# A change to a kernel

A Trainium2 kernel in raw Bass. Each change is traced through the code before it is run; then its result is given, and at the end why.

## The inputs

From the reference program:

~~~python
kernel_name = 'mk_gnn_preln_d1_gnn_r8_e1dc40'
_drawn_inputs = setup_inputs
def setup_inputs(seed: int=0):
    np.random.seed(seed)
    _w = jnp.asarray
    def _rec_inputs():
        import jax
        import jax.numpy as jnp
        _gk = jax.random.key(seed)
        x = -0.000202 + 1 * jax.random.normal(jax.random.fold_in(_gk, 1), (12500, 128), jnp.float32)
        src = jax.random.randint(jax.random.fold_in(_gk, 2), (200000,), 0, 12500, jnp.int32)
        dst = jax.random.randint(jax.random.fold_in(_gk, 3), (200000,), 0, 12500, jnp.int32)
        _o = jnp.argsort(dst, stable=True)
        src = src[_o]
        dst = dst[_o]
        edge_attr_128 = -8.16379e-05 + 0.999858 * jax.random.normal(jax.random.fold_in(_gk, 12), (200000, 128), jnp.float32)
        edge_weight = jax.random.uniform(jax.random.fold_in(_gk, 13), (200000,), jnp.float32, 0.0, 0.999998)
        return (x, src, dst, edge_attr_128, edge_weight)
    x, src, dst, edge_attr_128, edge_weight = _rec_inputs()
    def _L0_gnn_setup():
        import jax, jax.numpy as jnp
        import numpy as np
        N_NODES = 6250
        N_EDGES = 100000
        D = 128
        EPS = 1e-12
        key = jax.random.key(seed)
        ks = jax.random.split(key, 12)
        s = 1.0 / np.sqrt(D)
        return {'node_features': jax.random.normal(ks[0], (N_NODES, D), jnp.float32), 'edge_features': jax.random.normal(ks[1], (N_EDGES, D), jnp.float32), 'src': jax.random.randint(ks[2], (N_EDGES,), 0, N_NODES, jnp.int32), 'dst': jax.random.randint(ks[3], (N_EDGES,), 0, N_NODES, jnp.int32), 'edge_weight_raw': jax.random.uniform(ks[4], (N_EDGES,), jnp.float32), 'W_pool': jax.random.normal(ks[5], (D, D), jnp.float32) * s, 'b_pool': jnp.zeros((D,), jnp.float32), 'W1_self': jax.random.normal(ks[6], (D, D), jnp.float32) * s, 'W1_neigh': jax.random.normal(ks[7], (D, D), jnp.float32) * s, 'b1': jnp.zeros((D,), jnp.float32), 'W2_self': jax.random.normal(ks[8], (D, D), jnp.float32) * s, 'W2_neigh': jax.random.normal(ks[9], (D, D), jnp.float32) * s, 'b2': jnp.zeros((D,), jnp.float32)}
    _L0_gnn_all = _L0_gnn_setup()
    _L0_gnn_in = {k: v for k, v in _L0_gnn_all.items() if k in ('W_pool', 'b_pool', 'W1_self', 'W1_neigh', 'b1', 'W2_self', 'W2_neigh', 'b2')}
    del _L0_gnn_all
    return {'x': x, 'src': src, 'dst': dst, 'edge_attr_128': edge_attr_128, 'edge_weight': edge_weight, 'L0_gnn_W_pool': _L0_gnn_in['W_pool'], 'L0_gnn_b_pool': _L0_gnn_in['b_pool'], 'L0_gnn_W1_self': _L0_gnn_in['W1_self'], 'L0_gnn_W1_neigh': _L0_gnn_in['W1_neigh'], 'L0_gnn_b1': _L0_gnn_in['b1'], 'L0_gnn_W2_self': _L0_gnn_in['W2_self'], 'L0_gnn_W2_neigh': _L0_gnn_in['W2_neigh'], 'L0_gnn_b2': _L0_gnn_in['b2']}
def setup_inputs(seed=0):
    import zlib
    import numpy as np
    out = dict(_drawn_inputs(seed))
    spreads = {'L0_gnn_b_pool': (0.0, 0.8), 'L0_gnn_b1': (0.0, 0.8), 'L0_gnn_b2': (0.0, 0.1)}
    factors = {'edge_weight': 8.0, 'L0_gnn_W_pool': 8.0, 'L0_gnn_W1_neigh': 8.0, 'L0_gnn_W2_neigh': 8.0}
    for name, (base, spread) in spreads.items():
        noise = np.random.default_rng([zlib.crc32(name.encode()), seed]).standard_normal(out[name].shape)
        drawn = base * np.exp(spread * noise) if base else spread * noise
        out[name] = jnp.asarray(drawn.astype(out[name].dtype))
    for name, factor in factors.items():
        out[name] = (out[name] * factor).astype(out[name].dtype)
    return out
~~~

## The kernel

This version passes the check below. Parts that the changes do not touch are left out, as marked.

~~~python
from contextlib import ExitStack
import concourse.bass as bass
from concourse import mybir
P = 128
D = 128
N = 12500
E = 200000
NT = 98
NP = NT * P
TS = 1563
EP = TS * P
T = 16
NB = (TS + T - 1) // T
GT = 4
NGR = (NT + GT - 1) // GT
NG = 16
NX = 16
NS = 3
RW = D + 1
NRS = 3
# ... lines 21 to 31 stand in the diff
K1 = len(Q1) * NJ
# ... lines 33 to 40 stand in the diff
PICKS = {(phase, t + j * n // NJ): [] for phase, t, n in QUADS for j in range(NJ)}
# ... lines 42 to 77 stand in the diff
    return XAT[t] if t in XAT else K + AT[t]
# ... lines 79 to 84 left out
I32 = mybir.dt.int32
TWO = 0x40000000
U8 = mybir.dt.uint8
def tiles_of(g):
    if g >= NGR:
        return range(NGR * GT + (g - NGR) * GT, NGR * GT + (g - NGR + 1) * GT)
    return range(g * GT, min(g * GT + GT, NT))
# ... lines 92 to 102 stand in the diff
    return (OWN_FIRST + OWN_EACH * (g + 1)) // T + 1
def build(nc, x, src, srcq, srcr, dstx, ew, w_pool, b_pool, w1s, w1n, b1, w2s, w2n, b2, out):
    feat = nc.dram_tensor("feat_tab", (NP, D), F32).ap()
# ... lines 106 to 111 stand in the diff
        def sb(name, shape, dt=F32):
            return ctx.enter_context(nc.sbuf_tensor(name, shape, dt))
        def ps(name, shape, dt=F32):
            return ctx.enter_context(nc.psum_tensor(name, shape, dt))
        def sem(name):
            return ctx.enter_context(nc.semaphore(name))
        A = sb("A", [P, NT, D])
        AB = A[:, :, :].rearrange("p n d -> p (n d)").bitcast(BF16).rearrange("p (n k d) -> p n k d", k=2, d=D)
# ... lines 120 to 123 left out
        S = sb("S", [P, NS, T, RW])
        S2 = S[:, :, :, :].rearrange("p n t d -> p n (t d)")[:, :, 0:T * D].rearrange("p n (t d) -> p n t d", d=D)
        SR = (S, S2)
        TMP = S[:, NS - 1, :, :].rearrange("p t d -> p (t d)")[:, 0:TS]
# ... lines 128 to 143 stand in the diff
        WS = sb("WS", [P, TS])
        HL = sb("HL", [P, TS + 1])
        HB = HL[:, :].bitcast(BF16)[:, 0:TS]
# ... lines 147 to 152 stand in the diff
            for k in shape:
# ... lines 154 to 158 left out
        NR = part(NRS, GT, RW)
        NTT = part(2, GT, P)
        RST = part(3, GT, D)
        X = part(3, GT, D)
# ... lines 163 to 166 left out
        nident = sb("nident", [P, P], BF16)
        kcode = sb("kcode", [P, NJ])
# ... lines 169 to 171 left out
        F = sb("F", [P, 3, GT, D])
# ... lines 173 to 180 stand in the diff
        qi = sb("qi", [P, 1], I32)
# ... lines 182 to 193 left out
        iot = scr[:, :].bitcast(I32)
# ... lines 195 to 201 left out
        deg = sb("deg", [P, NT])
# ... lines 203 to 213 left out
        ki = rn[:, :].bitcast(I32)
        pT = [ps(f"pT{i}", [P, GT, P]) for i in range(2)]
        pM = [ps(f"pM{i}", [P, GT, D]) for i in range(2)]
# ... lines 217 to 223 stand in the diff
        s_srcx = sem("s_srcx")
# ... lines 225 to 238 left out
        s_fst = [sem(f"s_fst{i}") for i in range(3)]
# ... lines 240 to 249 left out
        s_mul = sem("s_mul")
# ... lines 251 to 257 left out
        s_oh = sem("s_oh")
        s_hist = sem("s_hist")
        s_hc = sem("s_hc")
        s_cum = sem("s_cum")
        s_e = sem("s_e")
        s_rp = sem("s_rp")
        s_rc = sem("s_rc")
# ... lines 265 to 275 left out
        s_rst = sem("s_rst")
# ... lines 277 to 284 left out
        s_qc = sem("s_qc")
        s_x2 = [sem(f"s_xx{i}") for i in range(3)]
        s_y = sem("s_y")
        s_si = [sem(f"s_si{i}") for i in range(2)]
# ... lines 289 to 295 stand in the diff
        s_qs = sem("s_qs")
        s_sp = sem("s_sp")
        s_sd = sem("s_sd")
        s_ring = [sem(f"s_ring{i}") for i in range(3)]
        s_os = [sem(f"s_os{i}") for i in range(3)]
        s_ost = [sem(f"s_ost{i}") for i in range(3)]
        def rows(tab, g):
            n = len(tiles_of(g))
            return tab[g * GT * P:(g * GT + n) * P, :].rearrange("(j p) d -> p j d", p=P)
        def uses(slot, n, of):
            return len(range(slot, of, n))
# ... lines 307 to 334 stand in the diff
            return A[:, g * GT:g * GT + len(tiles_of(g)), :]
        def in_quad(bank, n):
            return bank[:, 0:n * P].rearrange("p (k n) -> p k n", k=n)
# ... lines 338 to 348 left out
        def row_offsets(eng, k, p, name):
            regs = [eng.alloc_register(f"{name}{k}_{p + r}") for r in range(RL)]
            eng.load(regs, IX[k:k + 1, p:p + RL])
            return regs
# ... lines 353 to 357 left out
        def _(sp):
# ... lines 359 to 362 left out
            for i, n in enumerate(LOADS):
# ... lines 364 to 366 left out
                if i == 1:
                    sp.dma_start(W[:, 0, :], w_pool).then_inc(s_w, 16)
                    sp.dma_start(BB[:, :], b_pool.rearrange("(a d) -> a d", a=1).to_broadcast([P, D])).then_inc(s_bb, 16)
                if i == 3:
                    sp.dma_start(SRC[:, K:TS], src[:, K:TS]).then_inc(s_src, 16)
                    sp.dma_start(CUR[:, :], dstx[1:EP + 1].rearrange("(p t) -> p t", p=P)).then_inc(s_dst, 16)
                    sp.dma_start(PRV[:, :], dstx[0:EP].rearrange("(p t) -> p t", p=P)).then_inc(s_dst, 16)
# ... lines 374 to 381 stand in the diff
                sp.wait_ge(s_feat, g + 1)
                sp.dma_start(rows(feat, g), F[:, g % 3, 0:len(tiles_of(g)), :]).then_inc(s_fst[g % 3], 16)
            sp.wait_ge(s_qe, 1)
# ... lines 385 to 393 stand in the diff
                for r in range(RL):
                    p = i * RL + r
                    fetch_row(sp, GR[p:p + 1, k % NGS, :], phase, ahead[r], s_row[k % NGS])
            def store_blocks(phase):
# ... lines 398 to 401 left out
                load_chunk(phase, 0)
# ... lines 403 to 427 stand in the diff
                        sp.wait_ge(s_wc, b + 1)
                    sp.dma_start(tab[:, r[0]:r[-1] + 1, :], SR[phase][:, b % NS, 0:len(r), 0:w])\
                        .then_inc(s_sst[b % NS], 16)
            def load_nodes(g):
                if g >= 3:
                    sp.wait_ge(s_qt, g - 2)
                sp.dma_start(RST[:, g % 3, 0:len(tiles_of(g)), :], rows(htab, g)).then_inc(s_ring[g % 3], 16)
            def store_own(g):
                sp.wait_ge(s_qc, g + 1)
                sp.dma_start(rows(owntab, g), F[:, g % 3, 0:len(tiles_of(g)), :]).then_inc(s_os[g % 3], 16)
# ... lines 438 to 469 stand in the diff
                load_own(g)
            for g in range(NGR):
                sp.wait_ge(s_y, g + 1)
                sp.dma_start(rows(out, g), F[:, g % 3, 0:len(tiles_of(g)), :]).then_inc(s_ost[g % 3], 16)
# ... lines 474 to 540 left out
        def _(act):
# ... lines 542 to 556 left out
            for i in range(NGR + 3):
# ... lines 558 to 563 left out
                if i == 13:
                    act.wait_ge(s_m, 1)
# ... lines 566 to 573 stand in the diff
                    if p % RL == 0:
                        ahead[:] = row_offsets(act, len(RAT) + k, p, "arow")
                    fetch_row(act, GA[p:p + 1, k % NGS, :], phase, ahead[p % RL], s_arow[k % NGS])
            def multiply(phase, t):
# ... lines 578 to 597 left out
                if t % 4 == 0 and (phase or t >= 8):
                    act.wait_ge(s_cmb, phase * TS + max(t - 4, 0))
                act.activation(scaled(t), v, ACT.Copy, scale=EW[:, t:t + 1]).then_inc(s_mul, 1)
                if (phase, t) in TAKEN:
# ... lines 602 to 608 stand in the diff
            all_done(act, s_fst, NGR)
            for b in range(NB):
# ... lines 611 to 615 left out
                if b >= NS:
                    arrived(act, s_sst, b - NS)
                act.activation(S[:, b % NS, 0:len(r), D], WS[:, r[0]:r[-1] + 1], ACT.Copy).then_inc(s_wc, 1)
# ... lines 619 to 626 stand in the diff
                    normalise(NGR + b - 2)
                if 0 <= b - 5 < NGX - NGR:
                    rectify(NGR + b - 5)
            for g in range(NGR):
                r = tiles_of(g)
                act.wait_ge(s_rst, g + 1)
                for j in r:
                    ins = act.activation(F[:, g % 3, j % GT, :], RST[:, g % 3, j % GT, :], ACT.Square,
# ... lines 635 to 655 left out
        def _(dve):
            chain = [0]
            def link(ins):
                chain[0] += 1
                ins.then_inc(s_v, 1)
                dve.wait_ge(s_v, chain[0])
# ... lines 662 to 717 left out
            def prelude():
# ... lines 719 to 721 left out
                link(dve.tensor_scalar(WS[:, :], TMP[:, :], TMP[:, 0:1], None, ALU.is_equal, ALU.add,
                                       accum_out=cnt[:, :]))
# ... lines 724 to 732 stand in the diff
                dve.tensor_scalar(dg[:, 1, :], ident[:, :], TMP[:, TS - 1:TS], None, ALU.mult).then_inc(s_dg, 1)
# ... lines 734 to 738 left out
                link(dve.tensor_tensor_scan(cwx[:, 1:P + 1], abc[:, :], pC[:, P:2 * P], 0.0, ALU.mult, ALU.add))
# ... lines 740 to 745 stand in the diff
                b, i = t // T, t % T
# ... lines 747 to 750 left out
                elif i == 0 and phase:
                    dve.wait_ge(s_sst[b], 16 * uses(b, NS, NB))
# ... lines 753 to 759 left out
                if phase == 0:
                    ins = dve.scalar_tensor_tensor(out=o, in0=prev, scalar=C[:, t:t + 1], in1=g,
                                                   op0=ALU.add, op1=ALU.max)
                else:
                    ins = dve.scalar_tensor_tensor(out=o, in0=prev, scalar=M[:, t:t + 1], in1=g,
                                                   op0=ALU.mult, op1=ALU.add)
                ins.then_inc(s_cmb, 1)
            def one_hots(k):
                r = steps_of(k)
# ... lines 769 to 780 stand in the diff
                dve.wait_ge(s_hc, 1)
# ... lines 782 to 787 stand in the diff
                link(dve.scalar_tensor_tensor(out=ef[:, :], in0=inc[:, :], scalar=-1.0, in1=tot[:, :],
                                              op0=ALU.add, op1=ALU.subtract))
                link(dve.tensor_tensor(inc[:, :], ef[:, :], pC[:, 256:256 + NT], ALU.add))
                dve.tensor_scalar(eidx[:, :], inc[:, :], 0.0, None, ALU.max).then_inc(s_e, 1)
            def carry(phase):
                w = (abc, cbc)[phase == 0]
                dve.wait_ge(s_lt, phase + 1)
                dve.tensor_tensor_scan(CX[:, 1:P + 1], w[:, :], pC[:, 0:P], 0.0,
                                       (ALU.mult, ALU.add)[phase == 0],
                                       (ALU.add, ALU.max)[phase == 0]).then_inc(s_cx, 1)
# ... lines 798 to 800 left out
                dve.wait_ge(s_fg, 16 * (phase + 1))
# ... lines 802 to 841 stand in the diff
                if i == 0 and b == H0:
                    dve.wait_ge(s_hl, 1)
# ... lines 844 to 851 stand in the diff
                    stats(NGR + b - 1)
# ... lines 853 to 856 left out
            for b in range(NB):
                for t in steps_of(b):
                    combine(0, t)
                    for u, j in PICKS.get((0, t), ()):
# ... lines 861 to 867 stand in the diff
                for j in r:
# ... lines 869 to 873 left out
            def copy_rows(phase, g):
                n = len(tiles_of(g))
# ... lines 876 to 886 stand in the diff
                                                   op0=ALU.mult, op1=ALU.add)
                return ins
            for i in range(NGR + 1):
                if i >= 1:
# ... lines 891 to 893 left out
                    add_scaled(0, g, RST[:, g % 3, :, :]).then_inc(s_rst, 1)
# ... lines 895 to 903 left out
            dve.wait_ge(s_b, 96)
# ... lines 905 to 911 stand in the diff
                    pick(u, j)
            carry(1)
            for i in range(NGR + 1):
                if i >= 1:
# ... lines 916 to 921 left out
                    dve.scalar_tensor_tensor(out=F[:, g % 3, 0:n, :], in0=pM[g % 2][:, 0:n, :], scalar=0.0,
                                             in1=X[:, g % 3, 0:n, :], op0=ALU.max,
                                             op1=ALU.add).then_inc(s_y, 1)
                if i < NGR:
# ... lines 926 to 936 stand in the diff
                    pe.wait_ge(s_h0, g - 1 if g < NGR else g)
                for j in tiles_of(g):
                    ins = pe.transpose(pT[bank(g)][:, j % GT, :], raw(g)[:, j % GT, :], ident[:, :])
                ins.then_inc(s_tp, 1)
            def pool_features(g):
# ... lines 942 to 944 left out
                for j in tiles_of(g):
                    ins = project(pM[bank(g)][:, j % GT, :], turned(g)[:, j % GT, :], 0)
# ... lines 947 to 954 left out
            pe.wait_ge(s_b, 96)
            def histogram(k):
# ... lines 957 to 963 stand in the diff
                pe.wait_ge(s_ac, u + 1)
# ... lines 965 to 1001 stand in the diff
                    pe.matmul(pC[:, P:2 * P], ones[:, :], dg[:, 1, :], start=True, stop=True).then_inc(s_bc, 1)
                if 0 <= b - 3 < NGX - NGR:
# ... lines 1004 to 1018 stand in the diff
                pe.transpose(pC[:, 0:P], SR[phase][:, last // T % NS, last % T, 0:D], ident[:, :]).then_inc(s_lt, 1)
                pe.wait_ge(s_cx, phase + 1)
                pe.transpose(pC[:, P:2 * P], CX[:, 0:P], ident[:, :]).then_inc(s_cp, 1)
            def node_stage(phase, read):
                for g in range(NGR):
                    k = phase * NGR + g
                    for j in tiles_of(g):
                        arrived(pe, s_n, j, phase * NT)
                        ins = pe.transpose(pT[g % 2][:, j % GT, :], NR[:, g % NRS, j % GT, 0:D], ident[:, :])
# ... lines 1028 to 1031 left out
                    for j in tiles_of(g):
                        ins = project(pM[g % 2][:, j % GT, :], NTT[:, g % 2, j % GT, :], (2, 4)[phase])
                    ins.then_inc(s_mm, 1)
            carry(0)
            node_stage(0, s_rst)
            pe.wait_ge(s_hn, NGR)
# ... lines 1038 to 1044 stand in the diff
                ins.then_inc(s_qt, 1)
            def project_own(g):
                pe.wait_ge(s_qh, g + 1)
                if g >= 1:
                    pe.wait_ge(s_qc, g)
                n = len(tiles_of(g))
# ... lines 1051 to 1067 stand in the diff
                    g = OWN[t + AHEAD]
# ... lines 1069 to 1089 left out
    srcq = np.stack([srcs[:, list(quad_steps(u))].T.reshape(-1) for u in range(QN)])
# ... lines 1091 to 1104 left out
~~~

## The check

Each version is built for the chip and then run in the instruction-level simulator with its race detector on. The run must end, and the outputs must be finite and agree with the reference within bounds. A version can fail by a data race, a semaphore race, a deadlock, NaN or inf, wrong values, a read of memory that it has not written, or a refusal by the build. The simulator fills memory that was never written with NaN and refuses most reads of bytes that still belong to an earlier tile. The race detector takes semaphore waits and drains, with what follows from them, as order. Queue order serves between TensorE's matmuls and transposes, except in the row-tile case below; on another engine it does not order a compute instruction's write after an earlier compute instruction's read, whatever the distance. It also counts as data races, when nothing orders them, two engines on one PSUM bank and 32-partition quadrant, reads included; two matmuls from different row tiles of one tiling mode into one bank and quadrant; and two Pool instructions in which different Q7 cores both read or both write the same 16 partitions, the cores being counted from each operand's start partition. A wait on an engine's compute instruction covers its earlier compute instructions. Most reads of SBUF or PSUM bytes last written under another tensor's name are refused, padding included.

## Change 1, to the kernel above

~~~diff
--- before.py
+++ after.py
@@ -21,11 +21,12 @@
 K = 88
 LOADS = [1, 1, 2, 4, 5, 6, 6]
 NGX = NGR + K // GT
-XAT = {320 + 6 * i: i for i in range(K)}
+XAT = {128 + 6 * i: i for i in range(K)}
 SEQ = [t for t in range(TS) if t not in XAT]
 NJ = NT // 2
 SPL = 76
-Q1 = [(0, T * 55 + 80 * i, 80) for i in range(8)]
+SPL1 = 160
+Q1 = [(0, 568 + 68 * i, 68) for i in range(14)]
 Q2 = [(1, SPL + 62 * i, 62) for i in range(22)]
 QUADS = Q1 + Q2
 QN = len(QUADS)
@@ -33,8 +34,9 @@
 NHOT = 4
 def quad_steps(u):
     phase, t, n = QUADS[u]
-    t = (t + n + (20, 25)[phase]) // 4 * 4
-    t += 4 * (t % 16 == 8)
+    t = (t + n + 25) // 4 * 4
+    while t % 16 == 8 or phase == 0 and any(t + i in XAT for i in range(4)):
+        t += 4
     return range(t, t + 4)
 def quad_mul(u):
     return QUADS[u][0] * TS + quad_steps(u)[-1] + 1
@@ -42,36 +44,42 @@
 for u, (phase, t, n) in enumerate(QUADS):
     for j in range(NJ):
         PICKS[phase, t + j * n // NJ].append((u, j))
-STARTS = {(phase, t // T): u for u, (phase, t, n) in enumerate(QUADS)}
-TAKEN = {(phase, t + n + (3, 7)[phase]): u for u, (phase, t, n) in enumerate(QUADS)}
-READ = {(phase, t + n + (7, 11)[phase]): u for u, (phase, t, n) in enumerate(QUADS)}
+SOURCES = {(phase, t // T - 3): u for u, (phase, t, n) in enumerate(QUADS)}
+TAKEN = {(phase, t + n + 7): u for u, (phase, t, n) in enumerate(QUADS)}
+READ = {(phase, t + n + 11): u for u, (phase, t, n) in enumerate(QUADS)}
 SPLIT = [(g, k) for r in range(0, NGR, 2) for k in range(3) for g in range(r, min(r + 2, NGR))]
 SPLIT_AT = {gk: n for n, gk in enumerate(SPLIT)}
 assert len(SPLIT) < SPL
+SPLIT_STEPS = {SPL1 + 4 * n: n for n in range(len(SPLIT))}
 PAT = {(QUADS[u][0], t): (u, i) for u in range(QN) for i, t in enumerate(quad_steps(u))}
 RL = 16
 CH = P // RL
 NGS = 2
-def chunk_block(c):
-    return 7 * c // 16
-def row_step(p):
-    return 2 * p // 3
-ROWT = [T * (chunk_block(CH * k + CH - 1) + 2) + 9 for k in range(27)]
-ROWA = [T * ((row_step(P * (m + 1)) + 8 + T - 1) // T) + 11 for m in range(17)]
-RAT = {(phase, t): phase * len(ROWT) + k for phase in range(2) for k, t in enumerate(ROWT)}
-AAT = {(phase, t): phase * len(ROWA) + m for phase in range(2) for m, t in enumerate(ROWA)}
-ROWORD = list(RAT)
-ROWORDA = list(AAT)
-NCH = CH * len(ROWT)
+STEPS = (SEQ, range(TS))
+PER = 6.9
+RATE = 1.4
+def chunk_block(phase, c):
+    return STEPS[phase][int(PER * c)] // T
+def row_block(phase, m):
+    return (STEPS[phase][int(P * (m + 1) / RATE)] + 8 + T - 1) // T
+ROWT = [(phase, T * (chunk_block(phase, CH * k + CH - 1) + 2) + 9) for phase in range(2) for k in range(26)]
+ROWA = [(phase, T * row_block(phase, m) + 11) for phase in range(2) for m in range((15, 16)[phase])]
+RAT = {pt: k for k, pt in enumerate(ROWT)}
+AAT = {pt: m for m, pt in enumerate(ROWA)}
+NRT = [len([1 for ph, t in ROWT if ph == phase]) for phase in range(2)]
+NRA = [len([1 for ph, t in ROWA if ph == phase]) for phase in range(2)]
+ROWORD = ROWT
+ROWORDA = ROWA
+ORDER = [{t: n for n, t in enumerate(steps)} for steps in STEPS]
 BYROW = {**RAT, **AAT}
 assert all(t < TS and t not in XAT and (phase, t) not in PAT for phase, t in BYROW)
 assert len(BYROW) == len(RAT) + len(AAT) <= P
 GORD = [(0, t) for t in SEQ if (0, t) not in PAT and (0, t) not in BYROW] + \
     [(1, t) for t in range(TS) if (1, t) not in PAT and (1, t) not in BYROW]
-LT = 8
 SLOT = {pt: n for n, pt in enumerate(GORD)}
 AT = {t: n for n, t in enumerate(SEQ)}
 H0 = 3
+HE = 92
 def slot_of(phase, t):
     return SLOT.get((phase, t))
 def column(t):
@@ -92,11 +100,16 @@
 def steps_of(b):
     return range(b * T, min(b * T + T, TS))
 def hist_of(b):
-    return [k for k in (2 * (b - H0), 2 * (b - H0) + 1) if 0 <= k < NB]
+    early = 2 * (30 - H0)
+    if b < 30:
+        return [k for k in (2 * (b - H0), 2 * (b - H0) + 1) if k >= 0]
+    return [k for k in range(early, NB) if 30 + (k - early) * (HE - 30) // (NB - early) == b]
 AHEAD = 16
 OWN_FIRST, OWN_EACH = 120, 57
 OWN = {OWN_FIRST + OWN_EACH * g: g for g in range(NGR + 1)}
 assert max(OWN) + AHEAD < TS and OWN_FIRST > len(SPLIT) + AHEAD
+def own_groups(b):
+    return [g for g in range(3 * b, 3 * b + 3) if 0 <= g < NGR]
 def own_load_block(g):
     return (OWN_FIRST + OWN_EACH * g - AHEAD) // T - 2
 def own_store_block(g):
@@ -106,6 +119,7 @@
     htab = nc.dram_tensor("h_tab", (NP, D), F32).ap()
     scan1 = nc.dram_tensor("scan1", (EP, RW), F32).ap()
     scan2 = nc.dram_tensor("scan2", (EP, D), F32).ap()
+    own1tab = nc.dram_tensor("own1_tab", (NP, D), F32).ap()
     owntab = nc.dram_tensor("own_tab", (NP, D), F32).ap()
     codes = nc.dram_tensor("codes", (QN, 8 * P), BF16).ap()
     with ExitStack() as ctx:
@@ -128,16 +142,10 @@
         SRC = sb("SRC", [P, TS], I32)
         nh, nl = T * NT, T * P
         CP = sb("CP", [P, nh + nl])
-        SI = CP[:, 0:8 * P].bitcast(I32).rearrange("p (k n) -> p k n", k=2)
-        SE = CP[:, 0:8 * P].bitcast(BF16).rearrange("p (k n) -> p k n", k=2)
-        OH = CP[:, 8 * P:24 * P].rearrange("p (k j n) -> p k j n", k=2, j=2)
-        HOT = CP[:, 8 * P:24 * P].bitcast(BF16).rearrange("p (k n) -> p k n", k=NHOT)
-        ROWS = CP[:, 24 * P:28 * P]
-        kc = sb("kc", [P, NT])
         CUR = CP[:, 0:TS].bitcast(I32)
         PRV = CP[:, nh:nh + TS].bitcast(I32)
-        HI = CP[:, 0:nh].bitcast(BF16).rearrange("p (k t n) -> p k t n", k=2, t=T)
-        LO = CP[:, nh:nh + nl].bitcast(BF16).rearrange("p (k t n) -> p k t n", k=2, t=T)
+        HI = CP[:, 0:nh].bitcast(BF16).rearrange("p (k n t) -> p k n t", k=4, t=8)
+        LO = CP[:, nh:nh + nl].bitcast(BF16).rearrange("p (k n t) -> p k n t", k=4, t=8)
         EW = sb("EW", [P, TS])
         M = sb("M", [P, TS])
         C = sb("C", [P, TS])
@@ -147,6 +155,11 @@
         LB = HL[:, :].bitcast(BF16)[:, TS + 1:2 * TS + 1]
         U = sb("U", [P, K * D])
         XR = U[:, :].rearrange("p (k d) -> p k d", d=D)
+        LO1 = U[:, 0:NT * P // 2].bitcast(BF16).rearrange("p (n d) -> p n d", d=D)
+        PB = (U[:, NT * P // 2:NT * P // 2 + 28 * P], CP[:, 0:28 * P])
+        SE = [v[:, 0:8 * P].rearrange("p (k n) -> p k n", k=2) for v in PB]
+        HOT = [v[:, 8 * P:24 * P].bitcast(BF16).rearrange("p (k n) -> p k n", k=NHOT) for v in PB]
+        ROWS = [v[:, 24 * P:28 * P] for v in PB]
         at = [0]
         def part(*shape):
             n = 1
@@ -173,8 +186,7 @@
         FR = sb("FR", [P, RW])
         CX = sb("CX", [P, P + 1])
         W = sb("W", [P, 5, D])
-        BR = sb("BR", [1, D])
-        BO = sb("BO", [P, D])
+        BO = [sb(f"BO{i}", [P, D]) for i in range(2)]
         ident = sb("ident", [P, P])
         upper = sb("upper", [P, P])
         ones = sb("ones", [P, P])
@@ -217,7 +229,6 @@
         pH = ps("pH", [P, 512])
         pR = [ps(f"pR{i}", [P, 512]) for i in range(2)]
         pC = ps("pC", [P, 512])
-        PH16 = pH[:, :].bitcast(BF16)
         s_w = sem("s_w")
         s_b = sem("s_b")
         s_bb = sem("s_bb")
@@ -289,7 +300,6 @@
         s_o2 = sem("s_o2")
         s_od = sem("s_od")
         s_ac = sem("s_ac")
-        s_ft = [sem(f"s_ft{i}") for i in range(K // LT + 1)]
         s_pq = sem("s_pq")
         s_qi = sem("s_qi")
         s_qe = sem("s_qe")
@@ -307,28 +317,31 @@
         def all_done(eng, sems, of, times=1):
             for i, s in enumerate(sems):
                 eng.wait_ge(s, 16 * uses(i, len(sems), of) * times)
-        def arrived(eng, sems, i, of=0):
+        def arrived(eng, sems, i, of=0, times=1):
             n = len(sems)
-            eng.wait_ge(sems[i % n], 16 * (uses(i % n, n, of) + i // n + 1))
-        iota_ps = pC[:, 384:512]
-        def table_tile(phase, j):
-            if phase:
-                return A[:, j, :]
-            return XR[:, j, :] if j < K else HL[:, (j - K) * D:(j - K + 1) * D]
+            eng.wait_ge(sems[i % n], 16 * (times * uses(i % n, n, of) + i // n + 1))
+        iota2 = pC[:, :].bitcast(BF16).rearrange("p (n t) -> p n t", t=8)
         def bank(g):
             return g % 2 if g < NGR else 0
-        def low_tile(j):
+        def low_tile(phase, j):
+            if phase == 0:
+                return LO1[:, j, :]
             return LOU[:, j, :] if j < LU else LOH[:, j - LU, :]
-        def third(g, k):
+        def third(phase, g, k):
             r = tiles_of(g)
             a, c = r[0], r[-1] + 1
             if k < 2:
                 return AB[:, a:c, k, :]
+            if phase == 0:
+                return LO1[:, a:c, :]
             return LOU[:, a:c, :] if c <= LU else LOH[:, a - LU:c - LU, :]
         def scaled(t):
             return (pT, pM)[t // 4 % 2][1][:, t % 4, :]
         def picked(u):
-            return (pM[0][:, :, :].rearrange("p a b -> p (a b)"), pC[:, :])[u % 2]
+            second = (pR[0], pC)[QUADS[u][0]]
+            return (pM[0][:, :, :].rearrange("p a b -> p (a b)"), second[:, :])[u % 2]
+        def sources(phase):
+            return (pR[1], pH)[phase][:, :]
         def raw(g):
             if g >= NGR:
                 return XR[:, (g - NGR) * GT:(g - NGR + 1) * GT, :]
@@ -374,8 +387,8 @@
                     sp.dma_start(EW[:, :], ew.rearrange("(p t) -> p t", p=P)).then_inc(s_ew, 16)
                     sp.dma_start(IX[:, :], srcr).then_inc(s_ixl, 16)
                     sp.dma_start(QX[0:QN, 4 * P:8 * P].bitcast(I32), srcq).then_inc(s_qi, 16)
-            sp.dma_start(BR[:, :], b1.rearrange("(a d) -> a d", a=1)).then_inc(s_b, 16)
-            sp.dma_start(BO[:, :], b2.rearrange("(a d) -> a d", a=1).to_broadcast([P, D])).then_inc(s_b, 16)
+            for i, b in enumerate((b1, b2)):
+                sp.dma_start(BO[i][:, :], b.rearrange("(a d) -> a d", a=1).to_broadcast([P, D])).then_inc(s_b, 16)
             for i, w in enumerate((w1s, w1n, w2s, w2n)):
                 sp.dma_start(W[:, i + 1, :], w).then_inc(s_b, 16)
             for g in range(NGR):
@@ -385,9 +398,9 @@
             sp.dma_start(codes, QB[0:QN, :]).then_inc(s_qs, 16)
             ahead = []
             def load_chunk(phase, c):
-                ahead[:] = row_offsets(sp, phase * len(ROWT) + c // CH, c % CH * RL, "row")
+                ahead[:] = row_offsets(sp, phase * NRT[0] + c // CH, c % CH * RL, "row")
             def fetch_chunk(phase, c):
-                k, i = phase * len(ROWT) + c // CH, c % CH
+                k, i = phase * NRT[0] + c // CH, c % CH
                 if i == 0 and k >= NGS:
                     ph, before = ROWORD[k - NGS]
                     sp.wait_ge(s_mul, ph * TS + before + 1)
@@ -403,25 +416,22 @@
                 all_done(sp, (s_fst, s_hst)[phase], NGR)
                 for b in range(NB):
                     r = steps_of(b)
-                    for i in range(K // LT + 1):
-                        if (phase, b) == (0, feat_block(i)):
-                            load_feat(i)
-                    if (phase, b) == (0, QUADS[0][1] // T - 2):
-                        load_sources(0)
-                        load_sources(1)
-                    v = STARTS.get((phase, b), 0) + 1
-                    if 2 <= v < QN:
-                        sp.wait_ge(s_o2, (v - 2) * NJ + 1)
-                        load_sources(v)
+                    if (phase, b) in SOURCES:
+                        load_sources(SOURCES[phase, b])
+                    if phase == 0:
+                        for g in own_groups(b - 1):
+                            store_own1(g)
+                        for g in own_groups(b - 3):
+                            load_feat(g)
                     if phase:
                         for g in range(NGR):
                             if b == own_load_block(g):
                                 load_nodes(g)
                             if b == own_store_block(g):
                                 store_own(g)
-                    for c in [c for c in range(NCH) if chunk_block(c) == b]:
+                    for c in [c for c in range(CH * NRT[phase]) if chunk_block(phase, c) == b]:
                         fetch_chunk(phase, c)
-                        if c + 1 < NCH:
+                        if c + 1 < CH * NRT[phase]:
                             load_chunk(phase, c + 1)
                     sp.wait_ge(s_cmb, phase * TS + r[-1] + 1)
                     if phase == 0:
@@ -438,32 +448,39 @@
             def load_own(g):
                 sp.dma_start(RST[:, g % 3, 0:len(tiles_of(g)), :], rows(owntab, g)).then_inc(s_ring[g % 3], 16)
             def load_sources(u):
-                if QUADS[u][0]:
-                    sp.dma_start(SE[:, u % 2, :], codes[u:u + 1, :].to_broadcast([P, 8 * P])).then_inc(s_si[u % 2], 16)
-                else:
-                    sp.dma_start(SI[:, u % 2, :], srcq[u:u + 1, :].to_broadcast([P, 4 * P])).then_inc(s_si[u % 2], 16)
-            def feat_block(i):
-                return (last_use(i) // T if i < K // LT else QUADS[0][1] // T - 3) + 1
-            def last_use(i):
-                return max(t for t, k in XAT.items() if k // LT == i)
-            def load_feat(i):
-                a, c = i * LT, (i * LT + LT if i < K // LT else NT)
-                if i == 0:
-                    all_done(sp, s_fst, NGR)
-                if i < K // LT:
-                    sp.wait_ge(s_mul, last_use(i) + 1)
-                    to = XR[:, a:c, :]
+                phase = QUADS[u][0]
+                if phase == 0:
+                    sp.wait_ge(s_mul, max(t for t, i in XAT.items() if i * D < NT * P // 2 + 8 * P) + 1)
                 else:
                     sp.wait_ge(s_hist, NB)
-                    to = HL[:, 0:(c - a) * D].rearrange("p (j d) -> p j d", d=D)
-                sp.dma_start(to, feat[a * P:c * P, :].rearrange("(j p) d -> p j d", p=P)).then_inc(s_ft[i], 16)
+                if u >= 2:
+                    sp.wait_ge(s_o2, (u - 2) * NJ + 1)
+                sp.dma_start(SE[phase][:, u % 2, :].bitcast(BF16), codes[u:u + 1, :].to_broadcast([P, 8 * P]))\
+                    .then_inc(s_si[u % 2], 16)
+            def store_own1(g):
+                sp.wait_ge(s_rc, g + 1)
+                sp.dma_start(rows(own1tab, g), raw(g)).then_inc(s_os[g % 3], 16)
+            def load_feat(g):
+                arrived(sp, s_os, g)
+                if g >= 3:
+                    arrived(sp, s_ring, g - 3)
+                sp.dma_start(raw(g), rows(feat, g)).then_inc(s_ring[g % 3], 16)
+            def load_own1(g):
+                if g >= 3:
+                    sp.wait_ge(s_rst, g - 2)
+                sp.dma_start(X[:, g % 3, 0:len(tiles_of(g)), :], rows(own1tab, g)).then_inc(s_ring[g % 3], 16)
             store_blocks(0)
+            sp.wait_ge(s_od, K1)
+            for g in range(3):
+                load_own1(g)
             for g in range(NGR):
                 sp.wait_ge(s_hn, g + 1)
                 sp.dma_start(rows(htab, g), A[:, g * GT:g * GT + len(tiles_of(g)), :])\
                     .then_inc(s_hst[g % 3], 16)
+                if g + 3 < NGR:
+                    load_own1(g + 3)
             store_blocks(1)
-            all_done(sp, s_os, NGR)
+            all_done(sp, s_os, NGR, 2)
             sp.wait_ge(s_qt, NGR)
             for g in range(3):
                 load_x(g)
@@ -566,8 +583,11 @@
                     act.activation(C[:, :], M[:, :], ACT.Identity, scale=-NEG, bias=neg[:, 0:1]).then_inc(s_c, 1)
             ahead = []
             def fetch_rows(phase, t):
-                for q in [q for q in range(3 * t // 2, 3 * (t + 1) // 2) if q < P * len(ROWA)]:
-                    k, p = phase * len(ROWA) + q // P, q % P
+                if t not in ORDER[phase]:
+                    return
+                n = ORDER[phase][t]
+                for q in [q for q in range(int(RATE * n), int(RATE * (n + 1))) if q < P * NRA[phase]]:
+                    k, p = phase * NRA[0] + q // P, q % P
                     if p == 0 and k >= NGS:
                         ph, before = ROWORDA[k - NGS]
                         act.wait_ge(s_mul, ph * TS + before + 1)
@@ -602,7 +622,7 @@
                     u = TAKEN[phase, t]
                     act.wait_ge(s_od, (u + 1) * NJ)
                     act.wait_ge(s_pq, u)
-                    act.activation(ROWS, picked(u), ACT.Copy).then_inc(s_ac, 1)
+                    act.activation(ROWS[phase], picked(u), ACT.Copy).then_inc(s_ac, 1)
             act.wait_ge(s_ew, 16)
             act.wait_ge(s_h0, NGR)
             act.wait_ge(s_ix, 1)
@@ -619,8 +639,6 @@
                 if b == 1:
                     act.activation(HB[:, :], PRV, ACT.Copy)
                     act.activation(LB[:, :], CUR, ACT.Copy).then_inc(s_hl, 1)
-                act.wait_ge(s_rp, b + 1)
-                act.activation(A[:, b, :], pR[b % 2][:, 0:D], ACT.Copy).then_inc(s_rc, 1)
                 if 0 <= b - 1 < NGX - NGR:
                     deviation(NGR + b - 1)
                 if 0 <= b - 2 < NGX - NGR:
@@ -724,9 +742,10 @@
                 link(dve.tensor_tensor(ac[:, :], eqf[:, :], M[:, 0:1], ALU.mult))
                 dve.tensor_tensor(q[:, :], qb[:, :], cnt[:, :], ALU.add).then_inc(s_q, 1)
                 link(dve.tensor_tensor_scan(TMP[:, :], M[:, :], EW[:, :], 0.0, ALU.mult, ALU.add))
-                dve.tensor_copy(iota_ps, iot[:, :])
+                again = S[:, 1, :, :].rearrange("p t d -> p (t d)")[:, 0:4 * P]
+                dve.tensor_copy(again.bitcast(BF16).rearrange("p (n t) -> p n t", t=8),
+                                iot[:, :].unsqueeze(2).to_broadcast([P, P, 8]))
                 dve.tensor_scalar(nident[:, :], ident[:, :], -1.0, None, ALU.mult)
-                dve.tensor_copy(kc[:, :], ki[:, :])
                 dve.tensor_scalar(kcode[:, :].bitcast(I32), ki[:, :].rearrange("p (j k) -> p j k", k=2)[:, :, 1],
                                   16, TWO, ALU.logical_shift_left, ALU.bitwise_or)
                 dve.tensor_scalar(dg[:, 0, :], ident[:, :], ac[:, 0:1], None, ALU.mult)
@@ -740,6 +759,7 @@
                 link(dve.tensor_tensor(scr[:, :], cwx[:, 0:P], ident[:, :], ALU.mult))
                 link(dve.tensor_reduce(cw1[:, :], scr[:, :], mybir.AxisListType.X, ALU.add))
                 dve.tensor_scalar(CUR[:, :], CUR[:, :], 127, None, ALU.bitwise_and)
+                link(dve.tensor_copy(pC[:, :], again))
                 dve.tensor_tensor_scan(WS[:, :], M[:, :], EW[:, :], cw1[:, 0:1], ALU.mult,
                                        ALU.add).then_inc(s_ws, 1)
             def combine(phase, t):
@@ -769,12 +789,15 @@
                 n = len(r)
                 if k >= 2:
                     dve.wait_ge(s_hist, k - 1)
-                c = slice(r[0], r[-1] + 1)
-                dve.tensor_tensor(HI[:, k % 2, 0:n, :], HB[:, c].unsqueeze(2).to_broadcast([P, n, NT]),
-                                  iota_ps[:, 0:NT].unsqueeze(1).to_broadcast([P, n, NT]), ALU.is_equal)
-                dve.tensor_tensor(LO[:, k % 2, 0:n, :], LB[:, c].unsqueeze(2).to_broadcast([P, n, P]),
-                                  iota_ps.unsqueeze(1).to_broadcast([P, n, P]),
-                                  ALU.is_equal).then_inc(s_oh, 1)
+                for h in range(0, n, 8):
+                    m = min(8, n - h)
+                    c = slice(r[0] + h, r[0] + h + m)
+                    v = 2 * (k % 2) + h // 8
+                    dve.tensor_tensor(HI[:, v, :, 0:m], HB[:, c].unsqueeze(1).to_broadcast([P, NT, m]),
+                                      iota2[:, 0:NT, 0:m], ALU.is_equal)
+                    ins = dve.tensor_tensor(LO[:, v, :, 0:m], LB[:, c].unsqueeze(1).to_broadcast([P, P, m]),
+                                            iota2[:, :, 0:m], ALU.is_equal)
+                ins.then_inc(s_oh, 1)
             def run_ends():
                 dve.wait_ge(s_hist, NB)
                 dve.tensor_copy(deg[:, :], pH[:, 0:NT]).then_inc(s_hc, 1)
@@ -782,6 +805,7 @@
                 dve.tensor_scalar(has[:, :], deg[:, :], 1.0, None, ALU.min)
                 link(dve.tensor_scalar(ef[:, :], deg[:, :], 1.0, None, ALU.max))
                 link(dve.reciprocal(rdeg[:, :], ef[:, :]))
+            def run_indices():
                 dve.wait_ge(s_cum, 1)
                 link(dve.tensor_copy(tot[:, :], pC[:, 0:NT]))
                 link(dve.tensor_tensor_scan(inc[:, :], ones[:, 0:NT], tot[:, :], 0.0, ALU.mult, ALU.add))
@@ -802,40 +826,33 @@
                 dve.tensor_tensor(FR[:, 0:D], FR[:, 0:D], scr[:, :],
                                   (ALU.add, ALU.max)[phase == 0]).then_inc(s_ff, 1)
             def pick(u, j):
-                k = u * NJ + j
-                if QUADS[u][0]:
-                    pick_split(u, j, k)
-                    return
+                phase, k = QUADS[u][0], u * NJ + j
                 if j == 0:
                     arrived(dve, s_si, u)
                     dve.wait_ge(s_o2, k)
-                    link(dve.tensor_copy(pH[:, :], SI[:, u % 2, :]))
-                if k >= 2:
-                    dve.wait_ge(s_od, k - 1)
-                dve.tensor_tensor(OH[:, k % 2, :, :], pH[:, :].unsqueeze(1).to_broadcast([P, 2, 4 * P]),
-                                  kc[:, 2 * j:2 * j + 2].unsqueeze(2).to_broadcast([P, 2, 4 * P]),
+                    link(dve.tensor_copy(sources(phase), SE[phase][:, u % 2, :]))
+                if k >= NHOT:
+                    dve.wait_ge(s_od, max(phase * K1, k - NHOT + 1))
+                dve.tensor_scalar(HOT[phase][:, k % NHOT, :], sources(phase).bitcast(BF16), kcode[:, j:j + 1], None,
                                   ALU.is_equal).then_inc(s_o2, 1)
-            def pick_split(u, j, k):
-                if j == 0:
-                    arrived(dve, s_si, u)
-                    dve.wait_ge(s_o2, k)
-                    link(dve.tensor_copy(pH[:, :], SI[:, u % 2, :].bitcast(F32)))
-                dve.wait_ge(s_od, max(K1, k - NHOT + 1))
-                dve.tensor_scalar(HOT[:, k % NHOT, :], PH16[:, :], kcode[:, j:j + 1], None,
-                                  ALU.is_equal).then_inc(s_o2, 1)
-            def split(n):
+            def split(phase, n):
                 g, k = SPLIT[n]
-                if n == 0:
+                if n == 0 and phase:
                     all_done(dve, s_hst, NGR)
-                dve.wait_ge(s_sp, n + 1)
-                dve.tensor_copy(third(g, k), in_quad(pR[g % 2], len(tiles_of(g)))).then_inc(s_sd, 1)
+                dve.wait_ge(s_sp, phase * len(SPLIT) + n + 1)
+                dve.tensor_copy(third(phase, g, k), in_quad(pR[g % 2], len(tiles_of(g)))).then_inc(s_sd, 1)
+            def add_own1(g):
+                dve.wait_ge(s_rp, g + 1)
+                n = len(tiles_of(g))
+                dve.tensor_tensor(raw(g), in_quad(pR[g % 2], n), BO[0][:, :].unsqueeze(1).to_broadcast([P, n, D]),
+                                  ALU.add).then_inc(s_rc, 1)
             def keep_own(g):
                 dve.wait_ge(s_qp, g + 1)
                 if g >= 3:
-                    arrived(dve, s_os, g - 3)
+                    arrived(dve, s_os, g - 3, NGR)
                 n = len(tiles_of(g))
                 dve.tensor_tensor(F[:, g % 3, 0:n, :], in_quad(pR[1], n),
-                                  BO[:, :].unsqueeze(1).to_broadcast([P, n, D]), ALU.add).then_inc(s_qc, 1)
+                                  BO[1][:, :].unsqueeze(1).to_broadcast([P, n, D]), ALU.add).then_inc(s_qc, 1)
             def beside(b, i):
                 if i == T - 1 and b == 0:
                     prelude()
@@ -844,8 +861,15 @@
                 for k in hist_of(b):
                     if i == (3, 11)[k % 2]:
                         one_hots(k)
-                if i == 0 and b == H0 + NB // 2 + 1:
+                if (b, i) == (HE + 1, 12):
                     run_ends()
+                if (b, i) == (HE + 2, 6):
+                    run_indices()
+                for n, g in enumerate(own_groups(b)):
+                    if i == 4 * n + 2:
+                        add_own1(g)
+                if T * b + i in SPLIT_STEPS:
+                    split(0, SPLIT_STEPS[T * b + i])
                 if i == 1 and 0 <= b - 2 < NGX - NGR:
                     scales(NGR + b - 2)
                 if i == 5 and 0 <= b - 1 < NGX - NGR:
@@ -861,7 +885,7 @@
                         pick(u, j)
                     beside(b, t % T)
             carry(0)
-            dve.wait_ge(s_rc, NB)
+            dve.wait_ge(s_od, K1)
             def node_scales(g):
                 r = tiles_of(g)
                 c = slice(r[0], r[-1] + 1)
@@ -876,11 +900,10 @@
                 dve.wait_ge(s_mt, phase * NGR + g + 1)
                 dve.tensor_copy(NTT[:, g % 2, 0:n, :], pT[g % 2][:, 0:n, :]).then_inc(s_nt, 1)
             def own_part(phase, j):
-                return RST[:, j // GT % 3, j % GT, :] if phase else A[:, j, :]
+                return (X, RST)[phase][:, j // GT % 3, j % GT, :]
             def add_scaled(phase, g, to):
                 dve.wait_ge(s_mm, phase * NGR + g + 1)
-                if phase:
-                    arrived(dve, s_ring, g, NGR)
+                arrived(dve, s_ring, g, NGR, (1, 3)[phase])
                 for j in tiles_of(g):
                     ins = dve.scalar_tensor_tensor(out=to[:, j % GT, :], in0=pM[g % 2][:, j % GT, :],
                                                    scalar=(sc1, sc2)[phase][:, j:j + 1], in1=own_part(phase, j),
@@ -905,7 +928,7 @@
             for t in range(TS):
                 combine(1, t)
                 if t < len(SPLIT):
-                    split(t)
+                    split(1, t)
                 if OWN.get(t, 0) >= 1:
                     keep_own(OWN[t] - 1)
                 for u, j in PICKS.get((1, t), ()):
@@ -926,11 +949,8 @@
                     copy_rows(1, i)
         @block.tensor
         def _(pe):
-            def project(o, lhs, w, biased=False):
-                ins = pe.matmul(o, lhs, W[:, w, :], start=True, stop=not biased)
-                if biased:
-                    ins = pe.matmul(o, ones[0:1, :], BR[:, :], start=False, stop=True)
-                return ins
+            def project(o, lhs, w):
+                return pe.matmul(o, lhs, W[:, w, :], start=True, stop=True)
             def turn(g):
                 pe.wait_ge(s_norm, g + 1)
                 if g >= 2:
@@ -957,7 +977,8 @@
                 pe.wait_ge(s_oh, k + 1)
                 r = steps_of(k)
                 for i, t in enumerate(r):
-                    ins = pe.matmul(pH[:, 0:NT], LO[:, k % 2, i, :], HI[:, k % 2, i, :],
+                    v = 2 * (k % 2) + i // 8
+                    ins = pe.matmul(pH[:, 0:NT], LO[:, v, :, i % 8], HI[:, v, :, i % 8],
                                     start=(t == 0), stop=(t == TS - 1))
                 ins.then_inc(s_hist, 1)
             def read_picked(u):
@@ -965,37 +986,49 @@
                 if u >= 1:
                     pe.wait_ge(s_mul, quad_mul(u - 1))
                 for i in range(4):
-                    ins = pe.transpose(pT[0][:, i, :], ROWS[:, i * P:(i + 1) * P], ident[:, :])
+                    ins = pe.transpose(pT[0][:, i, :], ROWS[QUADS[u][0]][:, i * P:(i + 1) * P], ident[:, :])
                 ins.then_inc(s_pq, 1)
             def picks(phase, t):
                 for u, j in PICKS.get((phase, t), ()):
                     k = u * NJ + j
-                    if u == 0 and 2 * j % LT == 0 and 2 * j <= K:
-                        pe.wait_ge(s_ft[2 * j // LT], 16)
-                    if j == 0 and u == 0:
+                    if k == 0:
                         pe.wait_ge(s_add, NGX)
-                        pe.wait_ge(s_e, 1)
+                        pe.wait_ge(s_sd, len(SPLIT))
                     if j == 0 and u >= 2:
                         pe.wait_ge(s_ac, u - 1)
                     pe.wait_ge(s_o2, k + 1)
-                    if phase:
-                        for i in range(2):
-                            hot = HOT[:, k % NHOT, 4 * P * i:4 * P * (i + 1)]
-                            v = 2 * j + i
-                            pe.matmul(picked(u), AB[:, v, 0, :], hot, start=(v == 0), stop=False)
-                            pe.matmul(picked(u), AB[:, v, 1, :], hot, start=False, stop=False)
-                            ins = pe.matmul(picked(u), low_tile(v), hot, start=False, stop=(v == NT - 1))
-                        ins.then_inc(s_od, 1)
-                        continue
-                    pe.matmul(picked(u), table_tile(phase, 2 * j), OH[:, k % 2, 0, :], start=(j == 0), stop=False)
-                    pe.matmul(picked(u), table_tile(phase, 2 * j + 1), OH[:, k % 2, 1, :], start=False,
-                              stop=(j == NJ - 1)).then_inc(s_od, 1)
+                    for i in range(2):
+                        hot = HOT[phase][:, k % NHOT, 4 * P * i:4 * P * (i + 1)]
+                        v = 2 * j + i
+                        pe.matmul(picked(u), AB[:, v, 0, :], hot, start=(v == 0), stop=False)
+                        pe.matmul(picked(u), AB[:, v, 1, :], hot, start=False, stop=False)
+                        ins = pe.matmul(picked(u), low_tile(phase, v), hot, start=False, stop=(v == NT - 1))
+                    ins.then_inc(s_od, 1)
                 if (phase, t) in READ:
                     read_picked(READ[phase, t])
+            def project_own1(g):
+                if g >= 2:
+                    pe.wait_ge(s_rc, g - 1)
+                n = len(tiles_of(g))
+                for i, j in enumerate(tiles_of(g)):
+                    ins = project(in_quad(pR[g % 2], n)[:, i, :], A[:, j, :], 1)
+                ins.then_inc(s_rp, 1)
+            def split(phase, n):
+                g, k = SPLIT[n]
+                o = in_quad(pR[g % 2], len(tiles_of(g)))
+                done = phase * len(SPLIT)
+                if k:
+                    pe.wait_ge(s_sd, done + SPLIT_AT[g, k - 1] + 1)
+                    pe.matmul(o, nident[:, :], third(phase, g, k - 1), start=False, stop=True,
+                              skip_group_check=True).then_inc(s_sp, 1)
+                else:
+                    if phase == 0:
+                        pe.wait_ge(s_rc, NGR)
+                        arrived(pe, s_ring, g)
+                    if g >= 2:
+                        pe.wait_ge(s_sd, done + SPLIT_AT[g - 2, 2] + 1)
+                    pe.matmul(o, ident[:, :], raw(g), start=True, stop=True).then_inc(s_sp, 1)
             for b in range(NB):
-                if b >= 2:
-                    pe.wait_ge(s_rc, b - 1)
-                project(pR[b % 2][:, 0:D], A[:, b, :], 1, True).then_inc(s_rp, 1)
                 if b == 1:
                     pe.wait_ge(s_dg, 1)
                     pe.matmul(pC[:, 0:P], ones[:, :], dg[:, 0, :], start=True, stop=True)
@@ -1004,15 +1037,20 @@
                     turn(NGR + b - 3)
                 if 0 <= b - 4 < NGX - NGR:
                     pool_features(NGR + b - 4)
-                for k in hist_of(b):
-                    histogram(k)
-                if b == H0 + NB // 2 + 1:
-                    pe.wait_ge(s_hc, 1)
-                    pe.matmul(pC[:, 256:256 + NT], upper[:, :], deg[:, :], start=True, stop=True)
-                    pe.matmul(pC[:, 0:NT], ones[:, :], deg[:, :], start=True,
-                              stop=True).then_inc(s_cum, 1)
+                for g in own_groups(b):
+                    project_own1(g)
                 for t in steps_of(b):
                     picks(0, t)
+                    if t in SPLIT_STEPS:
+                        split(0, SPLIT_STEPS[t])
+                    for k in hist_of(b):
+                        if t % T == (7, 15)[k % 2]:
+                            histogram(k)
+                    if t == T * (HE + 2):
+                        pe.wait_ge(s_hc, 1)
+                        pe.matmul(pC[:, 256:256 + NT], upper[:, :], deg[:, :], start=True, stop=True)
+                        pe.matmul(pC[:, 0:NT], ones[:, :], deg[:, :], start=True,
+                                  stop=True).then_inc(s_cum, 1)
             def carry(phase):
                 pe.wait_ge(s_cmb, (phase + 1) * TS)
                 last = TS - 1
@@ -1038,7 +1076,7 @@
             def turn_own(g):
                 if g >= 1:
                     pe.wait_ge(s_qh, g)
-                arrived(pe, s_ring, g)
+                arrived(pe, s_ring, g, NGR, 2)
                 n = len(tiles_of(g))
                 for i in range(n):
                     ins = pe.transpose(in_quad(pR[0], n)[:, i, :], RST[:, g % 3, i, :], ident[:, :])
@@ -1051,17 +1089,9 @@
                 for i in range(n):
                     ins = project(in_quad(pR[1], n)[:, i, :], NTT[:, g % 2, i, :], 3)
                 ins.then_inc(s_qp, 1)
-            for n, (g, k) in enumerate(SPLIT):
-                o = in_quad(pR[g % 2], len(tiles_of(g)))
-                if k:
-                    pe.wait_ge(s_sd, SPLIT_AT[g, k - 1] + 1)
-                    pe.matmul(o, nident[:, :], third(g, k - 1), start=False, stop=True,
-                              skip_group_check=True).then_inc(s_sp, 1)
-                else:
-                    if g >= 2:
-                        pe.wait_ge(s_sd, SPLIT_AT[g - 2, 2] + 1)
-                    pe.matmul(o, ident[:, :], raw(g), start=True, stop=True).then_inc(s_sp, 1)
-            pe.wait_ge(s_sd, len(SPLIT))
+            for n in range(len(SPLIT)):
+                split(1, n)
+            pe.wait_ge(s_sd, 2 * len(SPLIT))
             for t in range(TS):
                 picks(1, t)
                 if t + AHEAD in OWN:
~~~

### Trace

Step 1, the hunks in order.
- Constants: `XAT` starts at 128 instead of 320. `Q1` becomes 14 quads of 68 steps from 568, and `SPL1 = 160` and `SPLIT_STEPS` appear. `quad_steps`, `SOURCES`, `TAKEN`, `READ` and the row schedules `ROWT`/`ROWA` change.
- `hist_of` is stretched to block 90; `own_groups` gives three groups per block; `own1tab` is new.
- CP: `HI`/`LO` become `(k n t)`. In U, `LO1` and the phase-0 `SE`, `HOT` and `ROWS` are new. `BO` becomes two tiles; `kc`, `BR` and `PH16` go.
- PSUM: `iota2` fills pC, phase-0 `picked` uses pM[0]/pR[0], and phase-0 `sources` uses pR[1].
- SP: `load_sources`, `store_own1`, `load_feat`, `load_own1`; s_os and s_ring gain a round each.
- ACT: row fetches by `ORDER`; the pR copy goes.
- DVE: `again`, one_hots, run_indices, pick, split, add_own1, own_part.
- PE: project, histogram, picks, project_own1, split, cum matmuls.

Step 2, row schedules and asserts. NB = 98 and NGR = 25. The last phase-0 `ROWT` uses chunk 207: int(6.9*207) = 1428, `SEQ[1428]` = 1516, block 94, step 96*16+9 = 1545 < 1563. The last phase-0 `ROWA`: int(1920/1.4) = 1371, `SEQ` gives 1459, block 92, step 1483. These steps are odd, so none is in the even `XAT`. Their residues 9 and 11 are never quad steps, because quads are 4-aligned and skip residue 8. Row count is 52+31 = 83 <= 128. SP slot reuse: a new row starts nine chunks (about 62 steps) after the last chunk of row k-2, and that row's use is at most in the previous block. ACT waits on a step that it issued earlier. No cycle.

Step 3, quads. u=0: 568+68+25 = 661, giving 660. u=13: 1452+93 = 1545, giving 1544, residue 8, giving 1548..1551. `READ` is 1531 and `TAKEN` 1527, both below TS. `SOURCES` blocks are 32 (u=0) to 87 (u=13), then phase 1 block 1; spacing above 16 keeps keys unique. ACT at 660 needs PE at 647, which needs DVE picks up to 647 and ACT's own copy at 643, so DVE can supply them.

Step 4, are XR rows ready at 128? Group NGR+m is rectified on ACT in block m+5, and its first use is step 128+24m, block 8+1.5m. m=0: 5 against 8; m=21: 26 against 39. The multiply's wait and the adding lines are left out. The old placement, block 20+1.5m, also had uses before the last group, so a wait for all groups would already have hung there.

Step 5, does `LO1` overwrite XR rows still needed? `LO1` is U[0:6272], so group g covers XR slots 2g and 2g+1. Even g: the third part is n = 3g+4, step 176+12g; slot 2g+1 is used at 134+12g. Odd g: 168+12g. g=24: n=74, step 456, slot 48 at 416. DVE writes after combining later steps, which rests on s_mul. Closed.

Step 6, the phase-0 pick buffers in U. `SE` is 6272..7296, slots 49..56; load_sources waits for `max(...)` = 464, plus 1. `HOT` is 7296..9344, slots up to 72, last used at 560; the first pick is at 568. `ROWS` is 9344..9856, slots 73..76, last at 584; ACT writes at 643 after `act.wait_ge(s_od, (u + 1) * NJ)`. That chain passes DVE, which had s_mul, so it does not lean on ACT queue order.

Step 7, own part. PE block 0: groups 0 and 1 fill pR[0] and pR[1]; group 2 waits s_rc 1, which DVE gives at i=2. Middle, block 4: groups 12..14, the third waiting s_rc 13. Last: g=24 in block 8. Who orders DVE's read of `BO[0]`, with `dve.wait_ge(s_b, 96)` only much later? PE waits s_b 96 before its loop, and DVE's `dve.wait_ge(s_rp, g + 1)` inherits that. The operands are one PSUM and one SBUF input, which is legal.

Step 8, A traffic. The store waits s_rc g+1; load_feat waits that store on s_os, so the DMA write follows the DMA read, as the Trainium skill's DMA page requires of the completion semaphore. PE waits `arrived(pe, s_ring, g)`. The feat store is covered by `all_done(sp, (s_fst, s_hst)[phase], NGR)`.

Step 9, s_ring counts. Rounds are load_feat (0), load_own1 (1), load_nodes (2), load_own (3). Waits use times 0, `(1, 3)[phase]` and 2; they match. Can two loads on one semaphore be in flight? load_feat waits g-3; load_own1 waits s_rst; between rounds s_od K1 and s_hn NGR carry the arrivals. s_os: `arrived(dve, s_os, g - 3, NGR)` and `all_done(sp, s_os, NGR, 2)` agree.

Step 10, splits. PE n=0 at 160 waits s_rc 25 and the ring, n=2 waits s_sd 1, n=6 (g=2) waits s_sd 5, n=74 waits s_sd 73. DVE waits `s_sp` n+1 and phase 1 is offset by 75. Each of PE's waits points to an earlier step. pR banks are freed by `pe.wait_ge(s_sd, len(SPLIT))` before the first pick, and DVE has read all splits before it writes pR[1]. In the group's subtraction, the Trainium skill's PSUM page says a matmul without first_mm adds where bits are set; the start=True matmul set them.

Step 11, pC and iota. 512 fp32 words hold 128*8 bf16 values, written through S slot 1 as fp32, so the narrow-write rule is kept. Pairs of equal small integers are finite fp32 patterns. `again` was written before later links, so the copy sees it. PE's dg matmuls are finished and read before it. The next PE write to pC is at step 1504 behind s_hc, after the last one_hots in block 90. Phase-0 picks avoid pC. Whether `QX` shares S slot 1 is left out.

Step 12, histogram. Blocks 3..29 give k = 0..53; k=54 falls in block 30, k=97 in block 90. DVE acts at i 3 or 11, PE at 7 or 15. For k=97 with 11 steps, h=8 has m=3, v=3, and PE reads `LO[:, v, :, i % 8]` for i up to 10. `HI` is 4*98*8 = 3136 bf16, exactly nh; `LO` is 4096, exactly nl. run_ends at (93,12) and run_indices at (94,6) both exist. The reader of s_e on Pool is left out.

Step 13, `codes` is now first read in block 32. Its store counts s_qs; no printed line waits on it, and lines 398 to 401 and the other engines' are left out. The old phase-1 reads needed the wait too. A wait applying only in phase 1 would leave this read unordered; the printed text does not decide it.

Step 14, node stage. X lies in `LO1`'s bytes; SP and DVE both wait s_od K1 = 686, which is PE's last read of `LO1`. Reuse of X slots waits s_rst g-2. own1tab stores were awaited by load_feat. ROWS[0] was last read for u=13 before its quad steps, hence before `s_cmb` TS. Phase-1 `SE`/`HOT` in CP wait s_hist NB.

Step 15, weighing. No printed line yields a fault. The riskiest new access is `LO1` and `HOT[0]` over live XR rows, closed by DVE's own combine order. What remains are the unseen s_qs wait, the place of `QX` and the Pool's s_e wait. The forecast is a pass, with a data race on `codes` or `again` as the most likely alternative.

Verdict before the run: it passes the check (chance of passing: 73 in 100).

### Result

The version failed with a semaphore race.

~~~text
SemaphoreRace: SP (I-278) waits for semaphore $238 s_os0 >= 16, which can be met by SP (I-186) (incremented it to 16) and also by SP (I-272) (incremented it to 48): on hardware the wait may pass after either.
~~~

## Trying a fix

The message says that SP's wait for s_os0 >= 16 can be met by the increment to 16 or by the one to 48. The wait fits `arrived(sp, s_os, g)` in `load_feat(0)`. Group g uses `s_os[g % 3]`, so groups 0, 3 and 6 take s_os0 to 16, 32 and 48. SP stores groups 0 to 2 in block 1, 3 to 5 in block 2 and 6 to 8 in block 3, and only then calls `load_feat(0)`. `store_own1` waits only for `s_rc`, a compute count, so no store's increments are ordered after its predecessor's; partial increments from three stores could make up 16. The change set this off by adding these stores ahead of their loads. Each store from group 3 on has to follow the arrival of group g - 3. Waiting in `store_own1` supplies that and keeps both block schedules. The `s_ring` loads already have such a wait or an equivalent chain.

~~~diff
--- before.py
+++ after.py
@@ -459,4 +459,6 @@
                     .then_inc(s_si[u % 2], 16)
             def store_own1(g):
+                if g >= 3:
+                    arrived(sp, s_os, g - 3)
                 sp.wait_ge(s_rc, g + 1)
                 sp.dma_start(rows(own1tab, g), raw(g)).then_inc(s_os[g % 3], 16)
~~~

Before store 3 SP waits for 16 on s_os0, before store 6 for 32, so every increment that a later `load_feat` wait does not count follows those it does. The last three stores are awaited by `load_feat(22)` to `load_feat(24)` before phase 1 reuses the semaphores, so its counts stay right. Each new wait names an issued DMA, so no cycle arises. The remaining risk is a hidden second fault, in the unseen s_qs wait, the Pool lines or values. Chance of passing: 75 in 100.

The patched version passed the check.

The run confirms that waiting for store g - 3 in `store_own1` removes the reported race and that no second fault shows; the patched version was not run on a chip. The patch cures the fault and keeps the change whole. It gives up the overlap of stores that share a semaphore: store 3 is now issued only after store 0 has arrived, one block before `load_feat(0)` waits for it.

## Why change 1 failed

The deciding rule is on the Trainium skill's DMA page: when two DMAs in flight share a semaphore, engine completions of the later one can fill a count that is meant for the earlier one. The wait in `load_feat(0)` could then pass before store 0 has finished, so it does not show that store 0 has read `raw(0)`. Within one ring the load's write still comes after the store's read. Before the change `s_os` served only `store_own`, whose `s_qc` wait followed `arrived(dve, s_os, g - 3)` in `keep_own`.

The trace in hindsight. Step 9 went wrong. It asked "Can two loads on one semaphore be in flight?" and answered only for s_ring. For s_os it compared totals: "`arrived(dve, s_os, g - 3, NGR)` and `all_done(sp, s_os, NGR, 2)` agree". Agreeing counts do not bound the stores in flight. Step 8 closed the store-to-load order with the completion semaphore, as if its count could come only from the store being awaited. Step 15's "No printed line yields a fault" is false for the same reason: all the lines of this race are printed. Walking `own_groups(b - 1)` and `own_groups(b - 3)` through blocks 1 to 3 would have shown the overlap.

Step 10 also miscounts: n=74 is (24, 2), and `SPLIT_AT[g, k - 1] + 1` is 74, not 73; no fault follows. Step 1 says that s_ring gains one round, but it gains two, `load_feat` and `load_own1`; step 9 counts all four rounds. The remaining doubts named in step 15 are not faults that the check reported in the patched version.

To carry over. When a change adds DMAs that rotate over a few semaphores, list per semaphore what has been issued before each wait. Several DMAs may be in flight on it if the wait counts them all. A DMA that the wait does not count must be issued after that wait, or after the DMAs that it counts have arrived, even where all the totals agree.
